# Spiking attention block with a gated eight-expert mixture, streamed in time chunks

A Trainium2 kernel in raw Bass, and a series of changes to it. Each change is traced through the code, then its result is given.

The kernel cuts 512 time steps into 32 chunks of 16 and runs beats -2 to 38, in which each pipeline stage works on the chunk that its `LAG_` constant names. TensorE forms split high/low products in PSUM, ScalarE evacuates and normalises, VectorE runs the spiking membrane loop with layer-norm, gating and final-sum steps placed in its 32 slots per beat, and Pool computes reciprocal deviations and issues accumulating DMAs. Schedules such as `FILL`, `STEADY` and `DRAIN` say in which slot a beat issues each vector step, while beats 35 to 38 take separate tail code. Cumulative semaphores, most with counts computed from beat and lag by `value`, order the engines and guard reused buffers.

## The inputs

The reference program's inputs, by name, type and shape:

~~~text
L0_attn_x: float32 [16, 512, 256]
L0_attn_Wr: float32 [256, 256]
L0_attn_Wk: float32 [256, 256]
L0_attn_Wv: float32 [256, 256]
L0_attn_Wo: float32 [256, 256]
L0_attn_W1: float32 [1024, 256]
L0_attn_b1: float32 [1024]
L0_attn_W2: float32 [256, 1024]
L0_attn_b2: float32 [256]
L0_attn_ln1_g: float32 [256]
L0_attn_ln1_b: float32 [256]
L0_attn_ln2_g: float32 [256]
L0_attn_ln2_b: float32 [256]
L0_ffn_We: float32 [8, 256, 256]
L0_ffn_be: float32 [8, 256]
L0_ffn_Wg: float32 [256, 8]
L0_ffn_bg: float32 [8]
~~~

## The kernel

This version passes the check below. Parts that the changes do not touch are left out, as marked.

~~~python
import itertools
from contextlib import ExitStack
import concourse.bass as bass
from concourse import mybir
F32 = mybir.dt.float32
F32R = mybir.dt.float32r
U32 = mybir.dt.uint32
ALU = mybir.AluOpType
ACT = mybir.ActivationFunctionType
P = 128
B, T, D, F, E = 16, 512, 256, 1024, 8
STEPS = 16
N = STEPS * B
CHUNKS = T // STEPS
TILES = N // P
DK = D // P
FK = F // P
RKV_TILES = 3 * DK
EPS = 1e-5
THRESHOLD = 2.0
DECAY = 0.9
BATCH = 4
STATE_STEPS = STEPS + 2 * STEPS // BATCH
STATE_TAIL = BATCH
COL_H1 = RKV_TILES * B
COL_H2 = COL_H1 + FK * B
COLS = COL_H2 + DK * B
LAG_X = -2
LAG_RKV = -1
LAG_Y = 1
LAG_S = 3
LAG_Z = 5
LAG_M = 6
LAG_F = 7
LIF_BEATS = CHUNKS + 4
FIRST_STEADY = LAG_F
LAST_FULL = CHUNKS - 1 + LAG_Y
LAST_BEAT = CHUNKS - 1 + LAG_F
FIRST_TAIL = CHUNKS + LAG_S
C_B1, C_B2, C_G1, C_BE1 = 0, FK, FK + DK, FK + 2 * DK
C_BG = C_BE1 + DK
C_IOTA = C_BG + TILES * E
C_ID = C_IOTA + E
C_G2 = C_ID + P
C_BE2 = C_G2 + D
C_BEXP = C_BE2 + TILES * D
C_ALL = C_BEXP + D
PIECE = DK * D
PIECE0 = DK * (D + E)
W1_PIECES = DK * F // PIECE
W2_PIECES = FK * D // PIECE
PIECES = W1_PIECES + W2_PIECES + E
RAW_SLOTS = 6
WARM = 5
BRIDGE = 14
BRIDGE_ATTN, BRIDGE_T, BRIDGE_W1 = 46, 4, 8
BRIDGE_Y = 12
TERM_SLOTS = E - 2
ROW_HH, ROW_LH, ROW_HL = 0, 32, 64
STACK = ROW_HL + E
STEADY = dict(y=(0, 1, 2, 3, 4), y_low=5, z_sum=5, spikes_h1=(), fin_sum=5,
              gate=(6, 7, 8, 9, 10, 11, 12, 13, 14, 15, 17, 19), add_e0=(18, 22),
              ln1_sum=8, ln1_stats=(9, 9), ln1_aggr=10, ln1_norm=12, x1_low=19,
              ln2_stats=(11, 12), ln2_aggr=13, ln2_scale=(16, 17), ln2_add=19,
              ln3_stats=20, ln3_aggr=21, ln3_shift=24, x3_low=30,
              fin_add=24, fin_stats=25, fin_aggr=26, fin_shift=29)
FILL = dict(z_sum=-1, y=(-1,) * 5, spikes_h1=(-1, -1, -1, -1, 0, 1, 3, 5), fin_sum=-1,
            gate=(4, 5, 6, 7, 8, 10, 10, 11, 11, 12, 24, 26), add_e0=(13, 14),
            ln1_sum=2, ln1_stats=(3, 4), ln1_aggr=5, ln1_norm=8, x1_low=17,
            ln2_stats=(0, 0), ln2_aggr=1, ln2_scale=(5, 6), ln2_add=9,
            ln3_stats=10, ln3_aggr=11, ln3_shift=15, x3_low=28,
            fin_add=24, fin_stats=25, fin_aggr=26, fin_shift=31)
FILL_S = dict(FILL, spikes_h1=(0, 1, 2, 3, 3, 5, 6, 8), ln1_sum=4, ln1_stats=(5, 6), ln1_aggr=7, ln1_norm=10)
FIRST_Y = dict(FILL, ln1_sum=6, ln1_stats=(7, 8), ln1_aggr=9, ln1_norm=13)
X1_LOW = {1: 23, 3: 19, 4: 21, 6: 15}
DRAIN = dict(z_sum=-1, y=(-1,) * 5, spikes_h1=(-1,) * FK, fin_sum=9,
             gate=(-1, -1, -1, -1, 0, 1, 2, 3, 4, 4, 6, 7), add_e0=(11, 12),
             ln1_sum=-1, ln1_stats=(-1, -1), ln1_aggr=-1, ln1_norm=4, x1_low=-1,
             ln2_stats=(0, 1), ln2_aggr=2, ln2_scale=(3, 5), ln2_add=8,
             ln3_stats=9, ln3_aggr=10, ln3_shift=16, x3_low=25,
             fin_add=20, fin_stats=21, fin_aggr=22, fin_shift=31)
LAST_S = dict(DRAIN, ln3_shift=18, fin_add=22, fin_stats=23, fin_aggr=24, x3_low=26)
class Beat:
    def __init__(self, k):
        self.k = k
    @property
    def edge(self):
        return self.k < FIRST_STEADY or self.k > LAST_FULL
    @property
    def split_y(self):
        return self.k >= FIRST_STEADY and self.has(LAG_RKV)
    @property
    def late(self):
        return self.k > LAST_FULL
    @property
    def ahead(self):
        return self.late and Beat(self.k - 1).late and self.has(LAG_S)
    @property
    def tail(self):
        return self.k >= FIRST_TAIL
    @property
    def last_m(self):
        return self.k == LAST_BEAT - LAG_F + LAG_M
    @property
    def early(self):
        return self.k < FIRST_STEADY
    @property
    def dve_spikes(self):
        return FK if self.edge else 0
    def value(self, per, lag, add=0):
        return per * (self.k - lag) + add
    def has(self, lag):
        return 0 <= self.k - lag < CHUNKS + (lag == LAG_X)
    def lif(self):
        return 0 <= self.k < LIF_BEATS
    def chunk(self, lag):
        return self.value(1, lag)
    def slot(self, lag, slots):
        return (self.k - lag) % slots
# ... lines 120 to 122 left out
    def w2_fills(self):
        return self.fills(-4 if Beat(self.k - 1).has(LAG_Y) else 0)
    def loads(self, lag, slots):
        return 16 * ((self.k - lag) // slots + 1)
def some(n):
    return n > 0
def build(nc, x_T, x_tok, w_rkv, w_o, w_1, w_2, w_e0, w_e, consts, out):
    with ExitStack() as ctx:
        def sb(name, shape, dt=F32):
            return ctx.enter_context(nc.sbuf_tensor(name, shape, dt))
        def sem(name):
            return ctx.enter_context(nc.semaphore(name))
# ... lines 135 to 148 left out
        U = sb("U", [P, 2, STEPS, COLS])
        V = sb("V", [P, COLS])
# ... lines 151 to 185 left out
        ps_proj = ctx.enter_context(nc.psum_tensor("ps_proj", [P, 2, 2, N], F32))
        ps_attn = ctx.enter_context(nc.psum_tensor("ps_attn", [P, 2, 256], F32))
        ps_zx = ctx.enter_context(nc.psum_tensor("ps_zx", [P, 2, 256], F32))
        ps_e0 = ctx.enter_context(nc.psum_tensor("ps_e0", [P, TILES, 512], F32))
        ps_e = ctx.enter_context(nc.psum_tensor("ps_e", [P, 2, TILES, D], F32))
        consts_loaded = sem("consts_loaded")
        wrkv_loaded = [sem(f"wrkv_loaded{f}") for f in range(3)]
        wrkv_hi_ready, wrkv_lo_ready = sem("wrkv_hi_ready"), sem("wrkv_lo_ready")
        x_hi_ready, x_lo_ready = sem("x_hi_ready"), sem("x_lo_ready")
        xt_lowered = sem("xt_lowered")
        bias_hi_ready, bias_lo_ready = sem("bias_hi_ready"), sem("bias_lo_ready")
        wo_loaded, wo_hi_ready, wo_lo_ready = sem("wo_loaded"), sem("wo_hi_ready"), sem("wo_lo_ready")
        y_hi_ready, y_lo_ready = sem("y_hi_ready"), sem("y_lo_ready")
        raw_loaded = [sem(f"raw_loaded{i}") for i in range(RAW_SLOTS)]
        split_hi, w1_low_ready, low_written = sem("split_hi"), sem("w1_low_ready"), sem("low_written")
        raw_lowered = [sem(f"raw_lowered{i}") for i in range(RAW_SLOTS)]
        xt_loaded = [sem("xt_loaded0"), sem("xt_loaded1")]
        xa_loaded, xb_loaded = sem("xa_loaded"), sem("xb_loaded")
        out_stored, tail_stored = sem("out_stored"), sem("tail_stored")
        vec_set, pool_set = sem("vec_set"), sem("pool_set")
        proj_filled, proj_read = sem("proj_filled"), sem("proj_read")
        lif = sem("lif")
        state_steps = sem("state_steps")
        y_steps, attn_done, ln1_steps = sem("y_steps"), sem("attn_done"), sem("ln1_steps")
        x1n_ready, x1T_done, x1_ready = sem("x1n_ready"), sem("x1T_done"), sem("x1_ready")
        x1_hi_ready, x1_lo_ready = sem("x1_hi_ready"), sem("x1_lo_ready")
        s1_ready = sem("s1_ready")
        z_ready, zT_done, xb_ready = sem("z_ready"), sem("zT_done"), sem("xb_ready")
        ln2_steps, ln3_steps = sem("ln2_steps"), sem("ln3_steps")
        x3T_done, x3_hi_ready, x3_lo_ready = sem("x3T_done"), sem("x3_hi_ready"), sem("x3_lo_ready")
        rstd_ready = [sem(f"rstd_ready{i}") for i in range(4)]
        e0_done, expert_done = sem("e0_done"), sem("expert_done")
        gate_steps, gexp_ready = sem("gate_steps"), sem("gexp_ready")
        gateT_done, gateT_ready, bias_done = sem("gateT_done"), sem("gateT_ready"), sem("bias_done")
        e0_added, term_ready = sem("e0_added"), sem("term_ready")
        first_added, last_added, second_added = sem("first_added"), sem("last_added"), sem("second_added")
        even_added, odd_added = sem("even_added"), sem("odd_added")
        fin_steps, x3_ready, res_ready = sem("fin_steps"), sem("x3_ready"), sem("res_ready")
        Y_STEPS, LN1_STEPS, LN2_STEPS, LN3_STEPS, GATE_STEPS, FIN_STEPS = 2, 6, 8, 5, 15, 7
        ADDED = 16 * (E // 2 - 1)
        GATES_DONE = 13
        def experts_of(fill):
            if fill == E - 2:
                return (E - 1,), range(TILES)
            first = 1 + 2 * (fill // TILES)
            return (first, first + 1), (fill % TILES,)
        def term_fills(e):
            return min(2 * ((e + 1) // 2), E - 1)
        def pieces_of(p):
# ... lines 235 to 248 left out
        def negated(p):
            return p >= W1_PIECES
        def lowered_in(k):
            return [p for p in pieces_in(k - 1) if negated(p)]
        def bias_bank(k):
            return ps_attn if Beat(k).late else ps_zx
        def expert_bank(b, fill):
            if not b.tail:
                return ps_e[:, (b.slot(LAG_M, 2) * (E - 1) + fill) % 2]
            i = ((E - 1) * (b.k - FIRST_TAIL) + fill) % 4
            first = (FIRST_TAIL - LAG_M) * (E - 1) % 2
            return ps_e[:, (first + i) % 2] if i < 2 else ps_proj[:, i - 2]
        def res_of(b):
            return x1n if b.k == LAST_BEAT else xa if b.k == FIRST_TAIL else res
        def run_beats(beat):
            for k in range(LAG_X, LAST_BEAT + 1):
                beat(Beat(k))
        block = ctx.enter_context(nc.Block())
        @block.sync
        def _(sp):
            def load_xt(b):
                if some(b.value(1, LAG_X + 1)):
                    sp.wait_ge(x_lo_ready, b.value(1, LAG_X + 1))
                s = b.slot(LAG_X, 2)
                sp.dma_start(xt[:, s], x_T[b.chunk(LAG_X)]).then_inc(xt_loaded[s], 16)
            def beat(b):
                if b.has(LAG_X) and b.k != LAG_X + 1:
                    load_xt(b)
                if b.k == LAG_X:
                    for f in range(3):
                        sp.dma_start(wrkv_raw[:, f, :], w_rkv[f]).then_inc(wrkv_loaded[f], 16)
                for p in pieces_in(b.k):
                    src, _, _, n = pieces_of(p)
                    if p >= RAW_SLOTS and not negated(p - RAW_SLOTS):
                        sp.wait_ge(w1_low_ready, p - RAW_SLOTS + 1)
                    if p >= RAW_SLOTS and negated(p - RAW_SLOTS):
                        sp.wait_ge(low_written, p - RAW_SLOTS - W1_PIECES + 1)
                    sp.dma_start(term[:, p % RAW_SLOTS, 0:n], src).then_inc(raw_loaded[p % RAW_SLOTS], 16)
                if b.k == LAG_X:
                    load_xt(Beat(LAG_X + 1))
                    sp.dma_start(cst[:], consts).then_inc(consts_loaded, 16)
                    sp.dma_start(wo[:], w_o).then_inc(wo_loaded, 16)
                if b.has(LAG_Y - 1):
                    if some(b.value(LN1_STEPS, LAG_Y, 1)):
                        sp.wait_ge(ln1_steps, b.value(LN1_STEPS, LAG_Y, 1))
                    sp.dma_start(xa[:], x_tok[b.chunk(LAG_Y - 1)]).then_inc(xa_loaded, 16)
                if b.has(LAG_Z - 1):
                    if some(b.value(LN2_STEPS, LAG_Z, LN2_STEPS)):
                        sp.wait_ge(ln2_steps, b.value(LN2_STEPS, LAG_Z, LN2_STEPS))
                    sp.wait_ge(consts_loaded, 16)
                    sp.dma_start(xb[:], cst[:, C_BE2:C_BE2 + TILES * D].rearrange("p (j d) -> p j d", j=TILES)).then_inc(xb_loaded, 16)
            run_beats(beat)
        @block.tensor
        def _(pe):
            def split_product(dst, parts):
                mm, n = None, 3 * len(parts)
                i = 0
                for a_hi, a_lo, b_hi, b_lo in parts:
                    for lhs, rhs in ((a_hi, b_hi), (a_lo, b_hi), (a_hi, b_lo)):
                        mm = pe.matmul(dst, lhs, rhs, start=(i == 0), stop=(i == n - 1))
                        i += 1
                return mm
# ... lines 311 to 360 left out
            def w2(b, fill):
                bank = proj_bank(b, fill)
                pe.wait_ge(s1_ready, b.value(FK, LAG_S, FK))
                for e in range(DK):
                    for ft in range(FK):
# ... lines 366 to 391 left out
            def x3_tile(b, lag, k, j):
                s = b.slot(lag, 2)
                return x3_hi[:, s, k, j * P:(j + 1) * P], x3_lo[:, s, k, j * P:(j + 1) * P]
# ... lines 395 to 403 left out
            def expert(b, fill):
                if b.tail and (b.k > FIRST_TAIL or fill > 1):
                    if b.k == FIRST_TAIL and fill < 4:
                        pe.wait_ge(proj_read, b.fills())
                    elif b.last_m and fill == E - 2:
                        pe.wait_ge(last_added, fill - 4 - 1)
                    else:
                        pe.wait_ge(term_ready, b.value(E - 1, LAG_M, fill - 3))
                elif some(b.value(E - 1, LAG_M, fill - 1)):
                    pe.wait_ge(term_ready, b.value(E - 1, LAG_M, fill - 1))
                bank = expert_bank(b, fill)
                experts, tiles = experts_of(fill)
                rows = slice(experts[0] - 1, experts[-1])
                for j in tiles:
                    dst = bank if len(experts) == 2 else bank[:, j:j + 1, :]
                    mm = split_product(dst, [(*x3_tile(b, LAG_M, k, j), we_hi[:, rows, k * D:(k + 1) * D],
                                              we_lo[:, rows, k * D:(k + 1) * D]) for k in range(DK)])
                mm.then_inc(expert_done, 1)
            def gates_T(b):
                pe.wait_ge(gate_steps, b.value(GATE_STEPS, LAG_M, GATE_STEPS))
                if Beat(b.k - 1).late:
                    pe.wait_ge(fin_steps, b.value(FIN_STEPS, LAG_F, 1))
                for j in range(TILES):
                    mm = pe.transpose(ps_attn[0:STACK, j, 0:P], gate_parts[:, j, :].bitcast(F32), ident)
                mm.then_inc(gateT_done, 1)
            def biases(b):
                pe.wait_ge(gateT_ready, b.value(1, LAG_M, 1))
                if b.has(LAG_Z) and not b.late:
                    pe.wait_ge(x3_lo_ready, b.value(1, LAG_Z, 1))
                if b.k == LAG_M:
# ... lines 434 to 448 left out
            def bridge(dst, count):
                for _ in range(count):
                    pe.matmul(dst, wrkv_hi[:, 0, 0:P], wrkv_hi[:, 0, 0:D], start=True, stop=True)
            def tail(b):
                for part in (0, 1, 2, 3):
                    expert(b, part)
                if b.last_m:
                    gates_T(b)
                    for part in (4, 5):
                        expert(b, part)
                    biases(b)
                    expert(b, 6)
                    return
                for part in (4, 5):
                    expert(b, part)
                gates_T(b)
                x3_T(b)
                expert(b, 6)
                biases(b)
                after = Beat(b.k + 1)
                expert0(after)
                if after.has(LAG_Z):
                    z_T(after)
# ... lines 472 to 559 left out
        def _(act):
            def copy(out_, in_):
                return nc.scalar.activation(out_, in_, ACT.Identity)
            def negative(out_, in_):
                return nc.scalar.activation(out_, in_, ACT.Identity, scale=-1.0)
            def to_lif(b, fill, col, tiles, bias, scale=1.0):
# ... lines 566 to 568 left out
                if bias is None:
                    v = dst[:, :, col:col + tiles * B].rearrange("p t (g b) -> p g t b", b=B)
                    copy(v, ps_proj[:, bank, 0:tiles, :].rearrange("p g (t b) -> p g t b", b=B)).then_inc(proj_read, 1)
                    return
                for e in range(tiles):
# ... lines 574 to 577 left out
            def read_x1(b):
# ... lines 579 to 586 left out
                for dst, done in ((x1_hi[:], x1_hi_ready), (x1[:, slot], x1_ready)):
                    for k in range(DK):
                        nc.scalar.activation(dst[:, k, :], ps_attn[:, k, :], ACT.Identity,
                                             bias=cst[:, C_BE1 + k:C_BE1 + k + 1],
                                             scale=cst[:, C_G1 + k:C_G1 + k + 1]).then_inc(done, 1)
            def read_expert(b, fill):
                act.wait_ge(expert_done, b.value(E - 1, LAG_M, fill + 1))
                experts, tiles = experts_of(fill)
                bank = expert_bank(b, fill)
                for e in experts:
                    if e == 1:
                        if some(b.value(FIN_STEPS, LAG_M + 1)):
                            act.wait_ge(fin_steps, b.value(FIN_STEPS, LAG_M + 1))
                    elif some(b.value(ADDED, LAG_M + 1, 16 * (e // 2))):
                        act.wait_ge(odd_added if e % 2 else even_added, b.value(ADDED, LAG_M + 1, 16 * (e // 2)))
                if fill == 0:
                    act.wait_ge(gate_steps, b.value(GATE_STEPS, LAG_M, GATES_DONE))
                for e in experts:
                    for j in tiles:
                        dst = odd_sum[:, b.slot(LAG_M, 2), j, :] if e == 1 else term[:, e - 2, j * D:(j + 1) * D]
                        src = bank[:, e - experts[0] if len(experts) == 2 else j, :]
                        last = nc.scalar.activation(dst, src, ACT.Identity,
                                                    scale=gate[:, b.slot(LAG_M, 2), j, e:e + 1])
                last.then_inc(term_ready, 1)
# ... lines 611 to 618 left out
            def normalised(ln, dst, src):
                for j in range(TILES):
                    last = nc.scalar.activation(dst[:, j, :], src[:, j, :], ACT.Identity,
                                                bias=shift[ln][:, j:j + 1], scale=rstd[ln][:, j:j + 1])
                return last
            def read_x3(b):
                act.wait_ge(x3T_done, b.value(1, LAG_Z, 1))
                if some(b.value(E - 1, LAG_Z + 2, E - 1)):
                    act.wait_ge(expert_done, b.value(E - 1, LAG_Z + 2, E - 1))
                copy(x3_hi[:, b.slot(LAG_Z, 2)], ps_zx[:]).then_inc(x3_hi_ready, 1)
            def weight_high(p):
                _, hi, _, n = pieces_of(p)
                act.wait_ge(raw_loaded[p % RAW_SLOTS], 16 * (p // RAW_SLOTS + 1))
                (negative if negated(p) else copy)(hi, term[:, p % RAW_SLOTS, 0:n]).then_inc(split_hi, 1)
            def high_y(b):
                if some(b.value(1, LAG_Y)):
# ... lines 635 to 640 left out
            def norm_x1(b):
                act.wait_ge(ln1_steps, b.value(LN1_STEPS, LAG_Y, LN1_STEPS))
                normalised(0, x1n, x1n).then_inc(x1n_ready, 1)
            def norm_x3(b):
                act.wait_ge(ln3_steps, b.value(LN3_STEPS, LAG_Z, LN3_STEPS))
                if b.has(LAG_M):
                    act.wait_ge(e0_added, b.value(2, LAG_M, 2))
                if some(b.value(1, LAG_Z)):
                    act.wait_ge(x3T_done, b.value(1, LAG_Z))
                normalised(2, x3, w).then_inc(x3_ready, 1)
            def weigh(b):
                act.wait_ge(gate_steps, b.value(GATE_STEPS, LAG_M, 7))
                nc.scalar.activation(gexp[:], gdiff[:], ACT.Exp).then_inc(gexp_ready, 1)
            def turned_gates(b):
                act.wait_ge(gateT_done, b.value(1, LAG_M, 1))
                if some(b.value(1, LAG_M)):
                    act.wait_ge(bias_done, b.value(1, LAG_M))
                copy(gate_T[:], ps_attn[0:STACK, :, 0:P]).then_inc(gateT_ready, 1)
            def leave(b):
                act.wait_ge(fin_steps, b.value(FIN_STEPS, LAG_F, FIN_STEPS))
                normalised(3, res_of(b), res_of(b)).then_inc(res_ready, 1)
                act.wait_ge(res_ready, b.value(1, LAG_F, 1))
                act.dma_start(out[b.chunk(LAG_F)], res_of(b)[:]).then_inc(tail_stored if b.tail else out_stored, 16)
            def tail(b):
                if b.has(LAG_M):
                    weigh(b)
                    for part in (0, 1):
                        read_expert(b, part)
                if b.has(LAG_Z):
                    for part in (2, 3):
                        read_expert(b, part)
                    norm_x3(b)
                if b.has(LAG_M):
                    turned_gates(b)
                if b.has(LAG_Z):
                    read_expert(b, 4)
                    read_x3(b)
                    if b.k == FIRST_TAIL + 1:
                        leave(Beat(FIRST_TAIL))
                    for part in (5, 6):
                        read_expert(b, part)
                if b.k > FIRST_TAIL:
                    leave(b)
            def beat(b):
                if b.tail:
                    tail(b)
                    return
                if b.k == LAG_M:
                    act.wait_ge(low_written, PIECES - W1_PIECES)
                fill = 0
                if b.split_y:
# ... lines 692 to 735 left out
                if b.has(LAG_Y):
                    if b.has(LAG_S):
                        act.wait_ge(s1_ready, b.value(FK, LAG_S, FK))
                    for f in (0, 1):
                        to_lif(b, fill + f, COL_H1 + 2 * f * B, 2, C_B1 + 2 * f)
# ... lines 741 to 768 left out
                if b.k == LAG_X:
                    split_x(b)
                    for f in range(3):
                        act.wait_ge(wrkv_loaded[f], 16)
                        negative(wrkv_hi[:, f, :], wrkv_raw[:, f, :]).then_inc(wrkv_hi_ready, 1)
                if not b.has(LAG_Y):
                    for p in pieces_in(b.k)[:1 if b.k == LAG_X else E]:
                        weight_high(p)
                if b.has(LAG_X) and b.k > LAG_X + 1:
                    low_x(b)
                if b.has(LAG_M):
                    for part in (4, 5, 6):
                        read_expert(b, part)
                        if part == 4 and b.has(LAG_Z) and b.late:
                            read_x3(b)
                if b.has(LAG_F):
                    leave(b)
            run_beats(beat)
            act.wait_ge(out_stored, 16 * (FIRST_TAIL - LAG_F))
            act.wait_ge(tail_stored, 16 * (CHUNKS - FIRST_TAIL + LAG_F))
        @block.vector
        def _(dve):
            v = nc.vector
            def spikes_view(slot, tile, tiles):
                return U[:, slot, :, tile * B:(tile + tiles) * B]
            def lif_part(b, c0, c1):
                s = b.k % 2
                done = lif
                before = b.value(2 * STEPS, 0)
                def membrane(t):
                    if some(before + 2 * t):
                        dve.wait_ge(done, before + 2 * t)
# ... lines 801 to 808 left out
            def after(sem_, per, lag, b, n):
                dve.wait_ge(sem_, b.value(per, lag, n))
            def z_sum(b, k):
                if k == 0:
                    if some(b.value(1, LAG_Z)):
                        dve.wait_ge(zT_done, b.value(1, LAG_Z))
                    dve.wait_ge(x1_ready, b.value(DK, LAG_Z, DK))
                s2 = U[:, (b.k - 1) % 2, :, COL_H2 + k * B:COL_H2 + (k + 1) * B]
                v.scalar_tensor_tensor(out=z[:, k, :].rearrange("p (t b) -> p t b", b=B), in0=s2,
                                       scalar=THRESHOLD,
                                       in1=x1[:, b.slot(LAG_Z, 4), k, :].rearrange("p (t b) -> p t b", b=B),
                                       op0=ALU.is_ge, op1=ALU.add).then_inc(z_ready, 1)
# ... lines 821 to 841 left out
            def state_in_lif(b, slot):
                if not 0 <= b.k < CHUNKS:
                    return
                batch, part = divmod(slot - 7, 2 * BATCH)
                if slot in (2 * STEPS - 2, 2 * STEPS - 1):
                    state_step(b, STATE_STEPS - STATE_TAIL - 2 + slot - (2 * STEPS - 2))
                elif slot >= 7 and batch < STEPS // BATCH - 1 and part < 2 + BATCH:
                    state_step(b, (2 + BATCH) * batch + part)
# ... lines 850 to 867 left out
            def mean_shift(b, ln, steps, lag):
                dve.wait_ge(rstd_ready[ln], b.value(2, lag, 2))
                v.scalar_tensor_tensor(out=shift[ln][:], in0=mv[ln][:, :, 0], scalar=-1.0, in1=rstd[ln][:],
                                       op0=ALU.mult, op1=ALU.mult).then_inc(steps, 1)
            def ln1_sum(b):
                dve.wait_ge(attn_done, b.value(1, LAG_Y, 1))
                dve.wait_ge(xa_loaded, b.value(16, LAG_Y, 16))
                if some(b.value(1, LAG_Y)):
                    dve.wait_ge(x1T_done, b.value(1, LAG_Y))
                v.tensor_tensor(x1n[:], xa[:], ps_attn[:], ALU.add).then_inc(ln1_steps, 1)
            def ln2_scale(b, j):
                if j == 0 and some(b.value(1, LAG_Z)):
# ... lines 880 to 882 left out
            def ln2_add(b, j):
                v.scalar_tensor_tensor(out=w[:, j, :], in0=w[:, j, :], scalar=rstd[1][:, j:j + 1],
                                       in1=xb[:, j, :], op0=ALU.mult, op1=ALU.add).then_inc(ln2_steps, 1)
            def x1_low(b):
                dve.wait_ge(x1_ready, b.value(DK, LAG_Y, DK))
                dve.wait_ge(x1_hi_ready, b.value(DK, LAG_Y, DK))
                if some(b.fills()):
                    dve.wait_ge(proj_filled, b.fills())
                v.tensor_tensor(x1_lo[:], x1[:, b.slot(LAG_Y, 4)], x1_hi[:].bitcast(F32),
                                ALU.subtract).then_inc(x1_lo_ready, DK)
            def x3_low(b):
                dve.wait_ge(x3_hi_ready, b.value(1, LAG_Z, 1))
                s = b.slot(LAG_Z, 2)
# ... lines 896 to 965 left out
            def add_expert(b, fill):
# ... lines 967 to 972 left out
                else:
                    dve.wait_ge(last_added, {3: 1, 4: 2, 5: 4, 6: 6}[fill])
                if fill == E - 2:
                    for j in tiles:
# ... lines 977 to 981 left out
                for n, e in enumerate(experts):
# ... lines 983 to 987 left out
                    if n == 0:
                        op.then_inc(first_added, 1)
                op.then_inc(last_added, 1)
            def fin_stage(b, step):
                chain = lambda n: after(fin_steps, FIN_STEPS, LAG_F, b, n)
                if step == 0:
                    dve.wait_ge(bias_done, b.value(1, LAG_F, 1))
                    dve.wait_ge(term_ready, b.value(E - 1, LAG_F, E - 1))
                    last_term = term[:, E - 3, 0:PIECE].rearrange("p (j d) -> p j d", j=TILES)
                    v.tensor_tensor(last_term, last_term, bias_bank(b.k - 1)[:], ALU.add).then_inc(fin_steps, 1)
                if step == 1:
                    dve.wait_ge(even_added, b.value(ADDED, LAG_F, ADDED))
                    dve.wait_ge(odd_added, b.value(ADDED, LAG_F, ADDED))
                    stored = b.value(16, LAG_F, -16 if b.k == FIRST_TAIL + 1 else 0)
                    if b.k > FIRST_TAIL + 1:
                        dve.wait_ge(tail_stored, 16 * (b.k - FIRST_TAIL))
                    elif some(stored):
                        dve.wait_ge(out_stored, stored)
                    v.tensor_tensor(res_of(b)[:], acc[:, b.slot(LAG_F, 2)], odd_sum[:, b.slot(LAG_F, 2)],
                                    ALU.add).then_inc(fin_steps, 1)
                if step == 2:
                    for j in range(TILES):
                        if b.k == LAST_BEAT or j == 0:
                            chain(2 if b.k < LAST_BEAT else j + 1)
                        bn_stats(3, j, res_of(b)[:, j, :], fin_steps)
                if step == 3:
                    if b.k == LAST_BEAT:
                        dve.wait_ge(res_ready, b.value(1, LAG_F))
                    bn_aggr(b, 3, fin_steps, FIN_STEPS, LAG_F, 4)
                if step == 4:
                    mean_shift(b, 3, fin_steps, LAG_F)
# ... lines 1019 to 1030 left out
            def bias_low():
                dve.wait_ge(bias_hi_ready, 1)
                rows = slice(ROW_HL, STACK)
                v.scalar_tensor_tensor(out=bias_stack[rows, :], in0=bias_raw[rows, :], scalar=-1.0,
                                   in1=bias_stack[rows, :].bitcast(F32), op0=ALU.mult, op1=ALU.subtract).then_inc(bias_lo_ready, 1)
            def next_sum(b):
                dve.wait_ge(lif, b.value(2 * STEPS, 0, 2 * STEPS))
                z_sum(Beat(b.k + 1), 0)
                z_sum(Beat(b.k + 1), 1)
            def tail(b):
                halves = iter([half for t in range(STEPS) for half in ((0, t), (1, t))] if b.lif() else [])
                membrane_reset = lif_part(b, *lif_columns(b)) if b.lif() else ()
# ... lines 1043 to 1094 left out
            def last_experts(b):
# ... lines 1096 to 1109 left out
                dve.wait_ge(second_added, 16)
                dve.wait_ge(last_added, 3)
                v.tensor_tensor(total, total, odd_sum[:, b.slot(LAG_M, 2)], ALU.add).then_inc(last_added, 1)
                add_expert(b, 5)
                fin_stage(b, 4)
                dve.wait_ge(bias_done, b.value(1, LAG_M, 1))
                dve.wait_ge(last_added, 5)
                v.tensor_tensor(total, total, bias_bank(b.k)[:], ALU.add).then_inc(last_added, 1)
                add_expert(b, 6)
            def side(b, slot):
                split_w1(b, slot)
                if b.k == 0 and slot == 2:
                    x_low_second()
                if b.k == LAG_Y + 1 and slot == 2 * STEPS - 1:
                    bias_low()
                state_in_lif(b, slot)
                at = STEADY if not b.edge else FIRST_Y if b.k == LAG_Y else FILL_S if b.k == LAG_S + 1 else FILL if b.early else LAST_S if Beat(b.k + 1).tail else DRAIN
                if b.has(LAG_Z):
                    if slot == at["z_sum"]:
                        z_sum(b, 0)
                        z_sum(b, 1)
                if b.has(LAG_Y):
                    for step in range(5):
                        if slot == at["y"][step]:
                            y_stage(b, step)
                if b.split_y and slot == at["y_low"]:
                    dve.wait_ge(y_hi_ready, b.k - FIRST_STEADY + 1)
                    v.tensor_tensor(y_lo[:], y, y_hi[:].bitcast(F32), ALU.subtract).then_inc(y_lo_ready, 1)
                if b.k == LAG_S and slot == STEPS:
                    dve.wait_ge(wo_hi_ready, 1)
                    v.tensor_tensor(wo_lo[:], wo[:], wo_hi[:].bitcast(F32), ALU.subtract).then_inc(wo_lo_ready, 1)
                if b.has(LAG_S) and b.dve_spikes:
                    for ft in range(FK):
                        if slot == at["spikes_h1"][ft]:
# ... lines 1144 to 1209 left out
            def lif_columns(b):
                has = [0 <= b.k - lag < CHUNKS for lag in (0, 2, 4)]
                edges = [0, COL_H1, COL_H2, COLS]
                return edges[has.index(True)], edges[3 - has[::-1].index(True)]
            def spikes_h1(b, ft):
                if ft == 0 and some(b.w2_fills()):
                    dve.wait_ge(proj_filled, b.w2_fills())
# ... lines 1217 to 1219 left out
            def beat(b):
                if 0 < b.k <= LIF_BEATS:
                    dve.wait_ge(lif, b.value(2 * STEPS, 0))
                if b.has(LAG_Z) and b.tail:
                    tail(b)
                    return
                if b.last_m:
                    last_experts(b)
                    return
                if b.k == LAST_BEAT:
                    for step in (2, 3, 4):
                        fin_stage(b, step)
                    return
                side(b, -1)
                if b.lif():
                    c0, c1 = lif_columns(b)
                    if some(b.fills()):
                        dve.wait_ge(proj_read, b.fills())
                    membrane, reset = lif_part(b, c0, c1)
                    for t in range(STEPS):
                        membrane(t)
                        side(b, 2 * t)
                        reset(t)
                        side(b, 2 * t + 1)
                else:
                    for slot in range(2 * STEPS):
                        side(b, slot)
# ... lines 1247 to 1260 left out
        def _(pool):
            g = nc.gpsimd
            def reciprocal_std(b, ln, steps, per, lag, done):
                pool.wait_ge(steps, b.value(per, lag, done))
                g.tensor_scalar(veps[ln][:], mv[ln][:, :, 1], EPS, None, ALU.add).then_inc(rstd_ready[ln], 1)
                pool.wait_ge(rstd_ready[ln], b.value(2, lag, 1))
                g.tensor_tensor(rstd[ln][:], veps[ln][:], neg_half[:], ALU.pow).then_inc(rstd_ready[ln], 1)
            def spikes_h1(b, part):
                if part == 0:
                    if some(b.value(2 * STEPS, 0)):
                        pool.wait_ge(lif, b.value(2 * STEPS, 0))
                    if some(b.w2_fills()):
                        pool.wait_ge(proj_filled, b.w2_fills())
                for e in range(2):
                    ft = 2 * part + e
# ... lines 1276 to 1279 left out
            def lower_x(b):
                pool.wait_ge(x_hi_ready, b.value(1, LAG_X, 1))
                g.dma_start(xt[:, b.slot(LAG_X, 2)].rearrange("p k n -> p (k n)"),
                            x_hi[:].bitcast(F32).rearrange("p k n -> p (k n)"),
                            accum_op=ALU.add).then_inc(xt_lowered, 16)
            def lower_weight(p):
                _, hi, _, n = pieces_of(p)
                pool.wait_ge(split_hi, p + 1)
                g.dma_start(term[:, p % RAW_SLOTS, 0:n], hi.bitcast(F32), accum_op=ALU.add).then_inc(raw_lowered[p % RAW_SLOTS], 16)
            def add_even(b, lag, e):
                pool.wait_ge(term_ready, b.value(E - 1, lag, term_fills(e)))
                if e == 2:
                    pool.wait_ge(e0_added, b.value(2, lag, 2))
                if some(b.value(ADDED, lag, 16 * (e // 2 - 1))):
                    pool.wait_ge(even_added, b.value(ADDED, lag, 16 * (e // 2 - 1)))
                g.dma_start(acc[:, b.slot(lag, 2)].rearrange("p j d -> p (j d)"), term[:, e - 2, 0:PIECE],
                            accum_op=ALU.add).then_inc(even_added, 16)
            def add_odd(b, lag, e):
                pool.wait_ge(term_ready, b.value(E - 1, lag, term_fills(e)))
                if some(b.value(ADDED, lag, 16 * (e // 2 - 1))):
                    pool.wait_ge(odd_added, b.value(ADDED, lag, 16 * (e // 2 - 1)))
                if e == E - 1:
                    pool.wait_ge(fin_steps, b.value(FIN_STEPS, lag, 1))
                g.dma_start(odd_sum[:, b.slot(lag, 2)].rearrange("p j d -> p (j d)"), term[:, e - 2, 0:PIECE],
                            accum_op=ALU.add).then_inc(odd_added, 16)
            def add_bias(b):
                pool.wait_ge(xb_loaded, b.value(16, LAG_Z, 16))
                g.dma_start(xb[:], x_tok[b.chunk(LAG_Z)], accum_op=ALU.add).then_inc(xb_ready, 16)
            def beat(b):
                has_y, has_z, has_m, has_f = (b.has(lag) for lag in (LAG_Y, LAG_Z, LAG_M, LAG_F))
                if b.tail:
                    tail(b)
                    return
                if b.has(LAG_S):
                    for part in range((FK - b.dve_spikes) // 2):
                        spikes_h1(b, part)
                if has_z and b.late and not Beat(b.k - 1).late:
                    add_bias(b)
                if has_f:
                    add_even(b, LAG_F, 4)
                    add_odd(b, LAG_F, 5)
                if has_z and not b.late:
                    add_bias(b)
                if has_z and b.early:
                    reciprocal_std(b, 1, ln2_steps, LN2_STEPS, LAG_Z, 4)
                if has_y:
                    reciprocal_std(b, 0, ln1_steps, LN1_STEPS, LAG_Y, 5)
                if has_z and b.late:
                    reciprocal_std(b, 1, ln2_steps, LN2_STEPS, LAG_Z, 4)
                if has_f:
                    add_even(b, LAG_F, 6)
                if has_z and not b.early and not b.late:
                    reciprocal_std(b, 1, ln2_steps, LN2_STEPS, LAG_Z, 4)
                if has_f:
                    add_odd(b, LAG_F, 7)
                if b.has(LAG_X) and b.k > LAG_X + 1:
                    lower_x(b)
                if has_z:
                    reciprocal_std(b, 2, ln3_steps, LN3_STEPS, LAG_Z, 4)
                if has_m:
                    add_even(b, LAG_M, 2)
                if b.late and Beat(b.k + 1).has(LAG_Z):
                    add_bias(Beat(b.k + 1))
                if has_f:
                    reciprocal_std(b, 3, fin_steps, FIN_STEPS, LAG_F, 6)
                if has_m:
                    add_odd(b, LAG_M, 3)
                if Beat(b.k + 1).tail:
                    add_even(b, LAG_M, 4)
                    add_odd(b, LAG_M, 5)
                for p in lowered_in(b.k + 1):
                    lower_weight(p)
            def tail(b):
                if b.has(LAG_Z):
                    reciprocal_std(b, 1, ln2_steps, LN2_STEPS, LAG_Z, 4)
                if b.k < LAST_BEAT:
                    add_even(b, LAG_F, 6)
                    add_odd(b, LAG_F, 7)
                if b.last_m:
                    pool.wait_ge(term_ready, b.value(E - 1, LAG_M, 2))
                    g.dma_start(odd_sum[:, b.slot(LAG_M, 2)].rearrange("p j d -> p (j d)"), term[:, 0, 0:PIECE],
                                accum_op=ALU.add).then_inc(second_added, 16)
                if b.has(LAG_Z):
                    reciprocal_std(b, 2, ln3_steps, LN3_STEPS, LAG_Z, 4)
                    add_even(b, LAG_M, 2)
                    if Beat(b.k + 1).has(LAG_Z):
                        add_bias(Beat(b.k + 1))
                if b.has(LAG_Z):
                    add_odd(b, LAG_M, 3)
                    add_even(b, LAG_M, 4)
                if b.k == FIRST_TAIL:
                    add_odd(b, LAG_M, 5)
                if b.k > FIRST_TAIL:
                    pool.wait_ge(res_ready, b.value(1, LAG_F))
                reciprocal_std(b, 3, fin_steps, FIN_STEPS, LAG_F, 6)
                if b.has(LAG_Z) and b.k > FIRST_TAIL:
                    add_odd(b, LAG_M, 5)
            g.memset(neg_half[:], -0.5).then_inc(pool_set, 1)
            pool.wait_ge(pool_set, 1)
            run_beats(beat)
def kernel(**inputs):
    import numpy as np
    import concourse.bacc as bacc
    from concourse.bass_utils import run_bass_kernel_spmd
    a = {k: np.asarray(v) for k, v in inputs.items()}
    x = a["L0_attn_x"]
    by_time = x.transpose(1, 0, 2).reshape(CHUNKS, N, D)
    col = lambda v, n: v.reshape(n, P).T
    wide = lambda v: np.broadcast_to(v.reshape(1, -1), (P, v.size))
# ... lines 1389 to 1412 left out
    for name in arrays:
        arrays[name] = np.ascontiguousarray(arrays[name])
        args.append(nc.dram_tensor(name, arrays[name].shape, F32, kind="ExternalInput").ap())
    out = nc.dram_tensor("out", (CHUNKS, P, TILES, D), F32, kind="ExternalOutput").ap()
# ... lines 1417 to 1421 left out
~~~

## The check

Each version is built for the chip and then run in the instruction-level simulator with its race detector on. The run must end, and the outputs must be finite and agree with the reference within bounds. A version can fail by a data race (a PSUM bank conflict among them), a semaphore race, a deadlock, NaN or inf, wrong values, a read of memory that it has not written, or a refusal by the build. The simulator fills memory that was never written with NaN and refuses most reads of bytes that still belong to an earlier tile.

## Change 1, to the kernel above

~~~diff
--- before.py
+++ after.py
@@ -64,9 +64,9 @@
               ln2_stats=(11, 12), ln2_aggr=13, ln2_scale=(16, 17), ln2_add=19,
               ln3_stats=20, ln3_aggr=21, ln3_shift=24, x3_low=30,
               fin_add=24, fin_stats=25, fin_aggr=26, fin_shift=29)
-FILL = dict(z_sum=-1, y=(-1,) * 5, spikes_h1=(-1, -1, -1, -1, 0, 1, 3, 5), fin_sum=-1,
+FILL = dict(z_sum=-1, y=(-1,) * 5, spikes_h1=(-1,) * FK, fin_sum=-1,
             gate=(4, 5, 6, 7, 8, 10, 10, 11, 11, 12, 24, 26), add_e0=(13, 14),
-            ln1_sum=2, ln1_stats=(3, 4), ln1_aggr=5, ln1_norm=8, x1_low=17,
+            ln1_sum=1, ln1_stats=(2, 3), ln1_aggr=4, ln1_norm=7, x1_low=17,
             ln2_stats=(0, 0), ln2_aggr=1, ln2_scale=(5, 6), ln2_add=9,
             ln3_stats=10, ln3_aggr=11, ln3_shift=15, x3_low=28,
             fin_add=24, fin_stats=25, fin_aggr=26, fin_shift=31)
~~~

The change moves every `spikes_h1` step of the `FILL` schedule to slot -1 and issues the `ln1` sum, statistics, aggregate and shift one slot earlier. Two things are to be checked: whether the `proj_filled` count that `spikes_h1` awaits is reachable without vector work queued behind it, and whether `ln1_sum` in its new slot still follows `attn_done` and `x1T_done` without closing a cycle of waits.

Entry 0 of `spikes_h1` in `FILL` already stood at -1, and `if ft == 0 and some(b.w2_fills())` ties the `proj_filled` wait to that entry. Entries 4 to 7 move from slots 0, 1, 3 and 5 to -1 in beats 3, 5 and 6; beat 4 selects `FILL_S`. Ahead of `side(b, -1)` stands the `lif` wait at 32k, so the previous beat's 32 steps are finished. Between `side(b, -1)` and `membrane(0)` stands `dve.wait_ge(proj_read, b.fills())`. `w2_fills` applies an offset of -4 or 0 to that count, so it too is reached with every loop step still queued.

`ln1_sum` carries its waits in its body: `attn_done` at k, `xa_loaded` at 16k, `x1T_done` at k - 1. Going from slot 2 to slot 1, it overtakes one loop step, `membrane(1)`. That step serves LIF beat k; `attn_done` k concerns chunk k - 1, whose five `y` steps sit at -1, and `x1T_done` k - 1 belongs to the previous beat. Pool's `reciprocal_std` needs five `ln1` steps, issued through slot 4, before the shift at slot 7. No wait points backward.

Verdict: it passes the check.

Result: the version passed the check.

## Change 2, to the kernel above

This one passes the check and is taken as given; some later changes start from it.

~~~diff
--- before.py
+++ after.py
@@ -64,9 +64,9 @@
               ln2_stats=(11, 12), ln2_aggr=13, ln2_scale=(16, 17), ln2_add=19,
               ln3_stats=20, ln3_aggr=21, ln3_shift=24, x3_low=30,
               fin_add=24, fin_stats=25, fin_aggr=26, fin_shift=29)
-FILL = dict(z_sum=-1, y=(-1,) * 5, spikes_h1=(-1, -1, -1, -1, 0, 1, 3, 5), fin_sum=-1,
+FILL = dict(z_sum=-1, y=(-1,) * 5, spikes_h1=(0, 1, 2, 3, 3, 5, 6, 8), fin_sum=-1,
             gate=(4, 5, 6, 7, 8, 10, 10, 11, 11, 12, 24, 26), add_e0=(13, 14),
-            ln1_sum=2, ln1_stats=(3, 4), ln1_aggr=5, ln1_norm=8, x1_low=17,
+            ln1_sum=4, ln1_stats=(5, 6), ln1_aggr=7, ln1_norm=10, x1_low=17,
             ln2_stats=(0, 0), ln2_aggr=1, ln2_scale=(5, 6), ln2_add=9,
             ln3_stats=10, ln3_aggr=11, ln3_shift=15, x3_low=28,
             fin_add=24, fin_stats=25, fin_aggr=26, fin_shift=31)
~~~

## Change 3, on top of change 2

This one passes the check and is taken as given; some later changes start from it.

~~~diff
--- before.py
+++ after.py
@@ -70,15 +70,14 @@
             ln2_stats=(0, 0), ln2_aggr=1, ln2_scale=(5, 6), ln2_add=9,
             ln3_stats=10, ln3_aggr=11, ln3_shift=15, x3_low=28,
             fin_add=24, fin_stats=25, fin_aggr=26, fin_shift=31)
-FILL_S = dict(FILL, spikes_h1=(0, 1, 2, 3, 3, 5, 6, 8), ln1_sum=4, ln1_stats=(5, 6), ln1_aggr=7, ln1_norm=10)
 FIRST_Y = dict(FILL, ln1_sum=6, ln1_stats=(7, 8), ln1_aggr=9, ln1_norm=13)
-X1_LOW = {1: 23, 3: 19, 4: 21, 6: 15}
+X1_LOW = {1: 23, 2: 18, 3: 21, 4: 21, 6: 17}
 DRAIN = dict(z_sum=-1, y=(-1,) * 5, spikes_h1=(-1,) * FK, fin_sum=9,
              gate=(-1, -1, -1, -1, 0, 1, 2, 3, 4, 4, 6, 7), add_e0=(11, 12),
              ln1_sum=-1, ln1_stats=(-1, -1), ln1_aggr=-1, ln1_norm=4, x1_low=-1,
              ln2_stats=(0, 1), ln2_aggr=2, ln2_scale=(3, 5), ln2_add=8,
-             ln3_stats=9, ln3_aggr=10, ln3_shift=16, x3_low=25,
-             fin_add=20, fin_stats=21, fin_aggr=22, fin_shift=31)
+             ln3_stats=9, ln3_aggr=10, ln3_shift=14, x3_low=23,
+             fin_add=17, fin_stats=18, fin_aggr=19, fin_shift=31)
 LAST_S = dict(DRAIN, ln3_shift=18, fin_add=22, fin_stats=23, fin_aggr=24, x3_low=26)
 class Beat:
     def __init__(self, k):
@@ -201,7 +200,7 @@
         raw_lowered = [sem(f"raw_lowered{i}") for i in range(RAW_SLOTS)]
         xt_loaded = [sem("xt_loaded0"), sem("xt_loaded1")]
         xa_loaded, xb_loaded = sem("xa_loaded"), sem("xb_loaded")
-        out_stored, tail_stored = sem("out_stored"), sem("tail_stored")
+        out_stored = sem("out_stored")
         vec_set, pool_set = sem("vec_set"), sem("pool_set")
         proj_filled, proj_read = sem("proj_filled"), sem("proj_read")
         lif = sem("lif")
@@ -259,7 +258,7 @@
             first = (FIRST_TAIL - LAG_M) * (E - 1) % 2
             return ps_e[:, (first + i) % 2] if i < 2 else ps_proj[:, i - 2]
         def res_of(b):
-            return x1n if b.k == LAST_BEAT else xa if b.k == FIRST_TAIL else res
+            return x1n if b.k == LAST_BEAT else res
         def run_beats(beat):
             for k in range(LAG_X, LAST_BEAT + 1):
                 beat(Beat(k))
@@ -660,23 +659,22 @@
                 act.wait_ge(fin_steps, b.value(FIN_STEPS, LAG_F, FIN_STEPS))
                 normalised(3, res_of(b), res_of(b)).then_inc(res_ready, 1)
                 act.wait_ge(res_ready, b.value(1, LAG_F, 1))
-                act.dma_start(out[b.chunk(LAG_F)], res_of(b)[:]).then_inc(tail_stored if b.tail else out_stored, 16)
+                act.dma_start(out[b.chunk(LAG_F)], res_of(b)[:]).then_inc(out_stored, 16)
             def tail(b):
                 if b.has(LAG_M):
                     weigh(b)
                     for part in (0, 1):
                         read_expert(b, part)
+                if b.k == FIRST_TAIL + 1:
+                    leave(Beat(FIRST_TAIL))
                 if b.has(LAG_Z):
-                    for part in (2, 3):
+                    for part in (2, 3, 4):
                         read_expert(b, part)
                     norm_x3(b)
                 if b.has(LAG_M):
                     turned_gates(b)
                 if b.has(LAG_Z):
-                    read_expert(b, 4)
                     read_x3(b)
-                    if b.k == FIRST_TAIL + 1:
-                        leave(Beat(FIRST_TAIL))
                     for part in (5, 6):
                         read_expert(b, part)
                 if b.k > FIRST_TAIL:
@@ -784,8 +782,7 @@
                 if b.has(LAG_F):
                     leave(b)
             run_beats(beat)
-            act.wait_ge(out_stored, 16 * (FIRST_TAIL - LAG_F))
-            act.wait_ge(tail_stored, 16 * (CHUNKS - FIRST_TAIL + LAG_F))
+            act.wait_ge(out_stored, 16 * CHUNKS)
         @block.vector
         def _(dve):
             v = nc.vector
@@ -998,12 +995,9 @@
                 if step == 1:
                     dve.wait_ge(even_added, b.value(ADDED, LAG_F, ADDED))
                     dve.wait_ge(odd_added, b.value(ADDED, LAG_F, ADDED))
-                    stored = b.value(16, LAG_F, -16 if b.k == FIRST_TAIL + 1 else 0)
-                    if b.k > FIRST_TAIL + 1:
-                        dve.wait_ge(tail_stored, 16 * (b.k - FIRST_TAIL))
-                    elif some(stored):
-                        dve.wait_ge(out_stored, stored)
-                    v.tensor_tensor(res_of(b)[:], acc[:, b.slot(LAG_F, 2)], odd_sum[:, b.slot(LAG_F, 2)],
+                    if some(b.value(16, LAG_F)):
+                        dve.wait_ge(out_stored, b.value(16, LAG_F))
+                    v.tensor_tensor(res[:], acc[:, b.slot(LAG_F, 2)], odd_sum[:, b.slot(LAG_F, 2)],
                                     ALU.add).then_inc(fin_steps, 1)
                 if step == 2:
                     for j in range(TILES):
@@ -1123,7 +1117,7 @@
                 if b.k == LAG_Y + 1 and slot == 2 * STEPS - 1:
                     bias_low()
                 state_in_lif(b, slot)
-                at = STEADY if not b.edge else FIRST_Y if b.k == LAG_Y else FILL_S if b.k == LAG_S + 1 else FILL if b.early else LAST_S if Beat(b.k + 1).tail else DRAIN
+                at = STEADY if not b.edge else FIRST_Y if b.k == LAG_Y else FILL if b.early else LAST_S if Beat(b.k + 1).tail else DRAIN
                 if b.has(LAG_Z):
                     if slot == at["z_sum"]:
                         z_sum(b, 0)
@@ -1369,8 +1363,6 @@
                     add_even(b, LAG_M, 4)
                 if b.k == FIRST_TAIL:
                     add_odd(b, LAG_M, 5)
-                if b.k > FIRST_TAIL:
-                    pool.wait_ge(res_ready, b.value(1, LAG_F))
                 reciprocal_std(b, 3, fin_steps, FIN_STEPS, LAG_F, 6)
                 if b.has(LAG_Z) and b.k > FIRST_TAIL:
                     add_odd(b, LAG_M, 5)
~~~

## Change 4, on top of change 3

~~~diff
--- before.py
+++ after.py
@@ -218,6 +218,8 @@
         gateT_done, gateT_ready, bias_done = sem("gateT_done"), sem("gateT_ready"), sem("bias_done")
         e0_added, term_ready = sem("e0_added"), sem("term_ready")
         first_added, last_added, second_added = sem("first_added"), sem("last_added"), sem("second_added")
+        tile_done, tile_steps = [sem(f"tile_done{j}") for j in range(TILES)], [sem(f"tile_steps{j}") for j in range(TILES)]
+        tile_rstd, tile_left = [sem(f"tile_rstd{j}") for j in range(TILES)], [sem(f"tile_left{j}") for j in range(TILES)]
         even_added, odd_added = sem("even_added"), sem("odd_added")
         fin_steps, x3_ready, res_ready = sem("fin_steps"), sem("x3_ready"), sem("res_ready")
         Y_STEPS, LN1_STEPS, LN2_STEPS, LN3_STEPS, GATE_STEPS, FIN_STEPS = 2, 6, 8, 5, 15, 7
@@ -258,7 +260,7 @@
             first = (FIRST_TAIL - LAG_M) * (E - 1) % 2
             return ps_e[:, (first + i) % 2] if i < 2 else ps_proj[:, i - 2]
         def res_of(b):
-            return x1n if b.k == LAST_BEAT else res
+            return x1n if b.k == LAST_BEAT else xa if b.k == FIRST_TAIL else res
         def run_beats(beat):
             for k in range(LAG_X, LAST_BEAT + 1):
                 beat(Beat(k))
@@ -414,6 +416,9 @@
                 experts, tiles = experts_of(fill)
                 rows = slice(experts[0] - 1, experts[-1])
                 for j in tiles:
+                    if b.last_m and fill == E - 2 and j > 0:
+                        pe.wait_ge(last_added, fill - 4)
+                        bank = expert_bank(b, fill + j)
                     dst = bank if len(experts) == 2 else bank[:, j:j + 1, :]
                     mm = split_product(dst, [(*x3_tile(b, LAG_M, k, j), we_hi[:, rows, k * D:(k + 1) * D],
                                               we_lo[:, rows, k * D:(k + 1) * D]) for k in range(DK)])
~~~

The change declares per-tile semaphores, makes `res_of` return `xa` at `FIRST_TAIL`, and has `expert` put the second tile of the last fill in another bank after a `last_added` wait. Two things are to be checked: whether `fin_stage` step 1 writes the buffer that `res_of` gives its readers, and whether `add_expert` reads that second tile from the bank `expert` filled.

Step 1 of `fin_stage` is `v.tensor_tensor(res[:], acc[...], odd_sum[...], ALU.add)` in the version it starts from, and the diff leaves it alone. `FIRST_TAIL` is 35, and there `res_of` now returns `xa`. Step 2 takes its statistics from `res_of(b)[:, j, :]`, and `leave` runs `normalised(3, res_of(b), res_of(b))` and stores `res_of(b)[:]`. The sync queue loads `xa` under `b.has(LAG_Y - 1)`, beats 0 to 31, so its last load is `x_tok[31]`.

At beat 35 the sum for chunk 28 therefore goes into `res`, while statistics, normalisation and store all use the tokens of chunk 31. `out[28]`, time steps 448 to 463, receives the wrong data. The `fin_steps` waits count steps and not buffers, so each of them is still met, and the new wait's `last_added` count of 2 is below the 3 that `last_experts` awaits before `add_expert(b, 5)`; the run ends.

In beat 37, `expert_bank` gives index 0 for fill 6 and index 1 for fill 7, with `first` equal to 1: tile 0 goes to `ps_e[:, 1]` and tile 1 to `ps_e[:, 0]`. No line of `add_expert` changes. That beat carries chunk 31, so chunk 28 is wrong whichever bank the addition reads.

Verdict: it gives wrong values.

Result: the version gave wrong values.

~~~text
output 0 (16, 512, 256): relative error 2.514e-01 (under 2e-2 is asked for); farthest at (9, 457, 82): -3.537238121032715 for 2.5168166160583496
~~~

## Change 5, on top of change 3

~~~diff
--- before.py
+++ after.py
@@ -76,8 +76,8 @@
              gate=(-1, -1, -1, -1, 0, 1, 2, 3, 4, 4, 6, 7), add_e0=(11, 12),
              ln1_sum=-1, ln1_stats=(-1, -1), ln1_aggr=-1, ln1_norm=4, x1_low=-1,
              ln2_stats=(0, 1), ln2_aggr=2, ln2_scale=(3, 5), ln2_add=8,
-             ln3_stats=9, ln3_aggr=10, ln3_shift=14, x3_low=23,
-             fin_add=17, fin_stats=18, fin_aggr=19, fin_shift=31)
+             ln3_stats=9, ln3_aggr=10, ln3_shift=16, x3_low=25,
+             fin_add=20, fin_stats=21, fin_aggr=22, fin_shift=31)
 LAST_S = dict(DRAIN, ln3_shift=18, fin_add=22, fin_stats=23, fin_aggr=24, x3_low=26)
 class Beat:
     def __init__(self, k):
@@ -200,7 +200,7 @@
         raw_lowered = [sem(f"raw_lowered{i}") for i in range(RAW_SLOTS)]
         xt_loaded = [sem("xt_loaded0"), sem("xt_loaded1")]
         xa_loaded, xb_loaded = sem("xa_loaded"), sem("xb_loaded")
-        out_stored = sem("out_stored")
+        out_stored, tail_stored = sem("out_stored"), sem("tail_stored")
         vec_set, pool_set = sem("vec_set"), sem("pool_set")
         proj_filled, proj_read = sem("proj_filled"), sem("proj_read")
         lif = sem("lif")
~~~

The change returns the `ln3_shift`, `x3_low` and `fin` slots of `DRAIN` to later values and declares a `tail_stored` semaphore again. Two things are to be checked: whether the later `DRAIN` slots keep the vector steps in an order that the waits of Pool and the scalar queue can satisfy, and whether every wait on a store still names a semaphore that the stores increment.

`DRAIN` is selected in beat 33 alone: beat 34 has `Beat(b.k + 1).tail` and takes `LAST_S`, which overrides all five keys that change. In beat 33 the sequence was `ln3_shift` 14, `fin_add` 17, `fin_stats` 18, `fin_aggr` 19, `x3_low` 23, `fin_shift` 31; it becomes 16, 20, 21, 22, 25, 31, the same order, still behind `fin_sum`, `ln3_aggr` 10 and `add_e0` 11 and 12. Pool reaches `reciprocal_std` of `ln3` after `add_odd(b, LAG_F, 7)`, whose one wait on a VectorE step is for `fin_sum`'s; it then needs `ln3_steps` 144, given at slot 10, before the shift at 16. `reciprocal_std` 3 needs `fin_steps` 188, given by slot 22, ahead of slot 31. `x3_low` follows the shift that `norm_x3` awaits.

`leave` increments `out_stored` by 16 for each of beats 7 to 38, which is 512 over 32 stores. Step 1 waits for `b.value(16, LAG_F)`, 416 in beat 33, which the 26 stores of beats 7 to 32 supply, and the last scalar wait is `16 * CHUNKS`, 512. The redeclared `tail_stored` is neither awaited nor incremented, so no count depends on it.

Verdict: it passes the check.

Result: the version passed the check.

## Change 6, on top of change 3

~~~diff
--- before.py
+++ after.py
@@ -64,9 +64,9 @@
               ln2_stats=(11, 12), ln2_aggr=13, ln2_scale=(16, 17), ln2_add=19,
               ln3_stats=20, ln3_aggr=21, ln3_shift=24, x3_low=30,
               fin_add=24, fin_stats=25, fin_aggr=26, fin_shift=29)
-FILL = dict(z_sum=-1, y=(-1,) * 5, spikes_h1=(0, 1, 2, 3, 3, 5, 6, 8), fin_sum=-1,
+FILL = dict(z_sum=-1, y=(-1,) * 5, spikes_h1=(-1, -1, -1, -1, 0, 1, 3, 5), fin_sum=-1,
             gate=(4, 5, 6, 7, 8, 10, 10, 11, 11, 12, 24, 26), add_e0=(13, 14),
-            ln1_sum=4, ln1_stats=(5, 6), ln1_aggr=7, ln1_norm=10, x1_low=17,
+            ln1_sum=2, ln1_stats=(3, 4), ln1_aggr=5, ln1_norm=8, x1_low=17,
             ln2_stats=(0, 0), ln2_aggr=1, ln2_scale=(5, 6), ln2_add=9,
             ln3_stats=10, ln3_aggr=11, ln3_shift=15, x3_low=28,
             fin_add=24, fin_stats=25, fin_aggr=26, fin_shift=31)
~~~

The change moves the `spikes_h1` steps of `FILL` to earlier slots, four of them at -1, and the `ln1` steps two slots earlier, for all early beats that use `FILL`. Two things are to be checked: whether `spikes_h1` at beat `LAG_S + 1` awaits a `proj_filled` count reachable without later vector work, and whether the earlier `ln1` steps fit the `attn_done` and `rstd_ready` waits.

`FILL_S` does not exist in the version it starts from, so beat 4 also takes `FILL`, with spike entry 0 now at -1. There `dve.wait_ge(lif, ...)` at 128 precedes `side(b, -1)`, so the spikes read finished membranes. The spikes' own wait, for `proj_filled`, takes `b.w2_fills()`: `Beat(3).has(LAG_Y)` holds, so the offset is -4. Directly after `side(b, -1)`, ahead of `membrane(0)`, the queue waits for `proj_read` at `b.fills()`, the same count without the offset. In the version it starts from, every spike step stood behind that wait too, so both counts are reached with the spikes and the loop unissued, and the earlier wait needs nothing behind it. In `side`, the `y` steps at -1 are issued before the spikes.

`ln1_sum` goes from slot 4 to slot 2 and overtakes the loop steps `reset(1)` and `membrane(2)`. These serve LIF beat k, while its `attn_done` count k is for chunk k - 1, whose `y` steps are at -1. Statistics at 3 and 4 and the aggregate at 5 complete five `ln1_steps`. Pool takes them after, in beats 5 and 6, `ln2`'s four steps from slots 0 and 1, and raises `rstd_ready[0]` to 2k. The shift that awaits it is at slot 8, behind all of them.

Verdict: it passes the check.

Result: the version passed the check.

## Change 7, on top of change 2

~~~diff
--- before.py
+++ after.py
@@ -784,8 +784,7 @@
                 if b.has(LAG_F):
                     leave(b)
             run_beats(beat)
-            act.wait_ge(out_stored, 16 * (FIRST_TAIL - LAG_F))
-            act.wait_ge(tail_stored, 16 * (CHUNKS - FIRST_TAIL + LAG_F))
+            act.wait_ge(out_stored, 16 * CHUNKS)
         @block.vector
         def _(dve):
             v = nc.vector
@@ -998,12 +997,9 @@
                 if step == 1:
                     dve.wait_ge(even_added, b.value(ADDED, LAG_F, ADDED))
                     dve.wait_ge(odd_added, b.value(ADDED, LAG_F, ADDED))
-                    stored = b.value(16, LAG_F, -16 if b.k == FIRST_TAIL + 1 else 0)
-                    if b.k > FIRST_TAIL + 1:
-                        dve.wait_ge(tail_stored, 16 * (b.k - FIRST_TAIL))
-                    elif some(stored):
-                        dve.wait_ge(out_stored, stored)
-                    v.tensor_tensor(res_of(b)[:], acc[:, b.slot(LAG_F, 2)], odd_sum[:, b.slot(LAG_F, 2)],
+                    if some(b.value(16, LAG_F)):
+                        dve.wait_ge(out_stored, b.value(16, LAG_F))
+                    v.tensor_tensor(res[:], acc[:, b.slot(LAG_F, 2)], odd_sum[:, b.slot(LAG_F, 2)],
                                     ALU.add).then_inc(fin_steps, 1)
                 if step == 2:
                     for j in range(TILES):
@@ -1123,7 +1119,7 @@
                 if b.k == LAG_Y + 1 and slot == 2 * STEPS - 1:
                     bias_low()
                 state_in_lif(b, slot)
-                at = STEADY if not b.edge else FIRST_Y if b.k == LAG_Y else FILL_S if b.k == LAG_S + 1 else FILL if b.early else LAST_S if Beat(b.k + 1).tail else DRAIN
+                at = STEADY if not b.edge else FIRST_Y if b.k == LAG_Y else FILL if b.early else LAST_S if Beat(b.k + 1).tail else DRAIN
                 if b.has(LAG_Z):
                     if slot == at["z_sum"]:
                         z_sum(b, 0)
@@ -1369,8 +1365,6 @@
                     add_even(b, LAG_M, 4)
                 if b.k == FIRST_TAIL:
                     add_odd(b, LAG_M, 5)
-                if b.k > FIRST_TAIL:
-                    pool.wait_ge(res_ready, b.value(1, LAG_F))
                 reciprocal_std(b, 3, fin_steps, FIN_STEPS, LAG_F, 6)
                 if b.has(LAG_Z) and b.k > FIRST_TAIL:
                     add_odd(b, LAG_M, 5)
~~~

The change makes `fin_stage` step 1 write `res` and wait on `out_stored`, makes the final wait `out_stored` alone, stops selecting `FILL_S`, and removes a Pool wait on `res_ready`. Two things are to be checked: whether the stores issued by `leave` bring `out_stored` to every count awaited, and whether the buffer step 1 writes is the one `res_of` returns at `FIRST_TAIL`.

`leave` still ends in `.then_inc(tail_stored if b.tail else out_stored, 16)`. `FIRST_TAIL` is 35, so `out_stored` is raised in beats 7 to 34: 28 stores, 448. The stores of beats 35 to 38 go to `tail_stored`, which nothing awaits now. Step 1 of `fin_stage` in beat 36 waits for `b.value(16, LAG_F)`, 16 × 29 = 464. The stores that add to `out_stored` have no increment left, so VectorE parks there.

Twenty-nine beats of seven steps and step 0 leave `fin_steps` at 204. Pool's `reciprocal_std(b, 3, fin_steps, FIN_STEPS, LAG_F, 6)` wants 209 and ScalarE's `leave` wants 210, both needing the parked step and steps queued behind it. The last wait, `16 * CHUNKS`, asks for 512 of a semaphore that ends at 448.

Step 1 writes `res`, while `res_of` still returns `xa` at beat 35, so chunk 28 would be normalised and stored from the wrong buffer. That second fault shows only when outputs are compared, and the run never ends. The unselected `FILL_S` holds the same slots as `FILL`, and beat 36's rewrite of `rstd[3]` is never reached.

Verdict: it deadlocks.

Result: the version deadlocked.

~~~text
DeadlockException: Deadlock detected!
simulate(): machine quiescent with 14 timeline(s) still parked — deadlock:
  Core 0: DVE is stuck at I-18288 (TensorTensor, kernel.py:1002): out_stored (Sem135) is 448 and must be >= 464. Everything found on this core that adds to it has run; ACT I-10844 (DMACopy, kernel.py:663) is the last in program order.
  Core 0: PL is stuck at I-19913 (TensorScalarPtr, kernel.py:1261): fin_steps (Sem178) is 204 and must be >= 209. DVE I-18288 (TensorTensor, kernel.py:1002) would
~~~

## Change 8, on top of change 3

~~~diff
--- before.py
+++ after.py
@@ -64,9 +64,9 @@
               ln2_stats=(11, 12), ln2_aggr=13, ln2_scale=(16, 17), ln2_add=19,
               ln3_stats=20, ln3_aggr=21, ln3_shift=24, x3_low=30,
               fin_add=24, fin_stats=25, fin_aggr=26, fin_shift=29)
-FILL = dict(z_sum=-1, y=(-1,) * 5, spikes_h1=(0, 1, 2, 3, 3, 5, 6, 8), fin_sum=-1,
+FILL = dict(z_sum=-1, y=(-1,) * 5, spikes_h1=(-1,) * FK, fin_sum=-1,
             gate=(4, 5, 6, 7, 8, 10, 10, 11, 11, 12, 24, 26), add_e0=(13, 14),
-            ln1_sum=4, ln1_stats=(5, 6), ln1_aggr=7, ln1_norm=10, x1_low=17,
+            ln1_sum=1, ln1_stats=(2, 3), ln1_aggr=4, ln1_norm=7, x1_low=17,
             ln2_stats=(0, 0), ln2_aggr=1, ln2_scale=(5, 6), ln2_add=9,
             ln3_stats=10, ln3_aggr=11, ln3_shift=15, x3_low=28,
             fin_add=24, fin_stats=25, fin_aggr=26, fin_shift=31)
~~~

The change puts all `spikes_h1` steps of `FILL` at slot -1 and moves the `ln1` steps three slots earlier, for every early beat that uses `FILL`, `LAG_S + 1` included. Two things are to be checked: whether the `ln1` steps at their new slots wait only on work that can already proceed, and whether the `proj_filled` count awaited by `spikes_h1` is reachable before the beat's remaining vector work.

`ln1_sum` opens with waits for `attn_done` at k, `xa_loaded` at 16k and `x1T_done` at k - 1. Moving from slot 4 to slot 1 it overtakes the loop steps `membrane(1)`, `reset(1)` and `membrane(2)`, which serve LIF beat k. The attention it awaits is that of chunk k - 1, whose five `y` steps stay at -1, and the transpose belongs to the beat before. The sum, statistics at 2 and 3 and aggregate at 4 give `ln1_steps` its five. In beats 5 and 6 Pool first takes `ln2`'s four steps, issued at slots 0 and 1. The shift at 7 therefore finds every step behind `rstd_ready[0]` already issued.

All eight spike entries now sit at -1, beat 4 included. Only `ft == 0` carries the `proj_filled` wait, and VectorE's queue is strict FIFO, so the other seven follow it. Its count is `fills` with an offset of -4 or 0, and before `membrane(0)` the same queue must pass `proj_read` at `b.fills()` anyway, a wait that in the version it starts from stood ahead of every spike entry, so no loop step is needed. The `lif` wait at 32k before `side(b, -1)` completes the membranes that the spikes read.

Verdict: it passes the check.

Result: the version passed the check.
